# A change to a kernel

A Trainium2 kernel in raw Bass. Each change is traced through the code before it is run; then its result is given, and at the end why.

## The inputs

The reference program's inputs, by name, type and shape:

~~~text
L0_attn_x: float32 [2, 1024, 128]
L0_attn_Wqkv: float32 [128, 384]
L0_attn_Wo: float32 [128, 128]
L0_ffn_sg: float32 [352, 128]
L0_ffn_su: float32 [352, 128]
L0_ffn_sd: float32 [128, 352]
L0_ffn_rg: float32 [7, 352, 128]
L0_ffn_ru: float32 [7, 352, 128]
L0_ffn_rd: float32 [7, 128, 352]
L0_ffn_wr: float32 [7, 128]
L0_ffn_rb: float32 [7]
L1_attn_ln_gamma: float32 [128]
L1_attn_ln_beta: float32 [128]
L1_attn_W_qkv: float32 [384, 128]
L1_attn_b_qkv: float32 [384]
L1_attn_W_out: float32 [128, 128]
L1_attn_b_out: float32 [128]
L1_ffn_wq: float32 [128, 128]
L1_ffn_wk: float32 [128, 128]
L1_ffn_wv: float32 [128, 128]
L1_ffn_wp: float32 [128, 128]
L1_ffn_wo: float32 [128, 128]
L1_ffn_ln1_g: float32 [128]
L1_ffn_ln1_b: float32 [128]
L1_ffn_ln2_g: float32 [128]
L1_ffn_ln2_b: float32 [128]
L1_ffn_sel_w: float32 [128, 32]
L1_ffn_keys: float32 [32, 128, 128]
L1_ffn_values: float32 [32, 128, 128]
~~~

## The kernel

This version passes the check below. Parts that the changes do not touch are left out, as marked.

~~~python
from contextlib import ExitStack, contextmanager
import numpy as np
import concourse.bass as bass
from concourse import mybir
from concourse.alu_op_type import AluOpType as ALU
F32 = mybir.dt.float32
F32R = mybir.dt.float32r
BF16 = mybir.dt.bfloat16
ACT = mybir.ActivationFunctionType
AX = mybir.AxisListType
P = 128
NB, L = 2, 1024
H, DH = 16, 8
NH = NB * H
TT = NB * L // P
GT, GW = 4, 512
NG = TT // GT
QT = L // P
EPS = 1e-5
SCALE = DH ** -0.5
KR = 32
# ... lines 22 to 28 left out
SLOTS = 4
def tables():
# ... lines 31 to 35 left out
    rope = np.stack([np.cos(ang), np.sin(ang) * sign], 1).astype(np.float32)
    finv = (1.0 / 10000.0 ** (np.arange(0, P, 2, dtype=np.float32) / P)).astype(np.float32)
    fang = finv.astype(np.float64)[:, None] * t.astype(np.float64)[None, :]
    s, c = np.sin(fang), np.cos(fang)
    rel = np.stack([np.concatenate([s, c]), np.concatenate([c, c]), np.concatenate([s, -s])], 1)
    return rope, rel.astype(np.float32)
class Steps:
# ... lines 43 to 49 left out
    def settle(self):
        self.eng.wait_ge(self.sem, self.now())
# ... lines 52 to 59 left out
def two_layers(nc, A, out):
    with ExitStack() as ctx:
        def sb(name, shape, dt=F32):
            return ctx.enter_context(nc.sbuf_tensor(name, shape, dt))
        def two(name, shape):
            with nc.sbuf_tensor(name + "_r", shape, F32R) as rounded:
                pass
            return sb(name, shape), rounded
        def sem(name):
            return ctx.enter_context(nc.semaphore(name))
        PS = ctx.enter_context(nc.psum_tensor("PS", [P, 8, GW], F32))
        def bank(b, dt=F32):
            return PS[:, b, :] if dt == F32 else PS[:, b, :].bitcast(dt)
        q_stack = nc.dram_tensor("q_stack", [NH, KR, L], F32)
        k_stack = nc.dram_tensor("k_stack", [NH, KR, L], F32)
        w_stack = nc.dram_tensor("w_stack", [NH, KR, 2 * P], F32)
        o_dram = nc.dram_tensor("o_dram", [NH, 4, 32, 256], F32)
        g_dram = nc.dram_tensor("g_dram", [NE1, TT * P], F32)
# ... lines 78 to 90 stand in the diff
        Qs, Qs_r = two("Qs", [P, SLOTS, L])
        Ks, Ks_r = two("Ks", [P, SLOTS, L])
        Vt, Vt_r = two("Vt", [P, NH, QT, DH])
        Va = sb("Va", [P, SLOTS, QT, VC])
        M = sb("M", [P, SLOTS, QT])
# ... lines 96 to 106 stand in the diff
        Als = [Al[:, 0, :], Al[:, 1, :], BIG_r[:, L:2 * L], BIG_r[:, 3 * L:4 * L]]
        wpp = BIG_r[:, 1024:1024 + 4 * P].rearrange("p (j f) -> p j f", j=2)
        st = sb("st", [P, GT, 6])
        mv = sb("mv", [P, GT, 2])
        sd = sb("sd", [P, 2, GT])
        xn = sb("xn", [P, GT, P])
        xTs = sb("xTs", [P, GW])
        qk = sb("qk", [P, 2, GW])
        rt = sb("rt", [P, 2, GW])
        At, tA = qk, rt
        kin = [qk[:, 1, :], PR[:, 2, 0:GW]]
        hls = [sb("hl", [P, 2, 2, GW], F32R), PR_r[:, 0:2, :].rearrange("p a (b t) -> p a b t", b=2)]
        rs = sb("rs", [P, NB, P])
        atu = rope[:].rearrange("p a (b t) -> p a b t", b=2)
        atn = sb("atn", [P, 2, GW])
        lg, lg2 = (BIG[:, k * 1024:k * 1024 + TT * (NE1 + 8)].rearrange("p (t x) -> p t x", t=TT) for k in range(2))
        gate = BIG[:, 2048:2048 + TT * NE1].rearrange("p (t x) -> p t x", t=TT)
        GTs = BIG[0:NE1, 4096:4096 + TT * P]
        m8 = sb("m8", [P, TT, 8])
        rp = sb("rp", [P, TT, 8])
        sm = sb("sm", [P, 2, TT])
        nil = sb("nil", [P, 1])
        gb = [Qs[:].rearrange("p s t -> p (s t)")[:, k * TT * P:(k + 1) * TT * P] for k in range(2)] + \
            [Ks[:].rearrange("p s t -> p (s t)")[:, TT * P:2 * TT * P]]
        wg = Ks[:].rearrange("p s t -> p (s t)")[:, 0:4 * FI].rearrange("p (s a f) -> p s a f", s=2, a=2)
        wd = Ks[:].rearrange("p s t -> p (s t)")[:, 4 * FI:4 * FI + 6 * P].rearrange("p (s c f) -> p s c f", s=2, c=3)
        h0 = BIG[:, 0:3 * GW].rearrange("p (c t) -> p c t", c=3)
        h0p = BIG_r[:, 3 * GW:15 * GW].rearrange("p (r a c t) -> p r a c t", r=2, a=2, c=3)
        sg = SRC[:].rearrange("p t d -> p (t d)")[:, 0:3 * GW].rearrange("p (c t) -> p c t", c=3)
        xw = rt
        xwp = [t[:].rearrange("p (a t) -> p a t", a=2) for t in (Eh, El)]
# ... lines 138 to 145 left out
        hf, hhi, hlo = (t[:, 4 * k * GW:4 * (k + 1) * GW].rearrange("p (a t) -> p a t", a=4)
                        for k, t in enumerate((BIG, BIG_r, BIG_r)))
# ... lines 148 to 167 left out
        v_ready, s_done, max_done, mt_done, mt_copied = map(
            sem, "v_ready s_done max_done mt_done mt_copied".split())
        st_done, exp_done, pv_done, o_copied = map(
            sem, "st_done exp_done pv_done o_copied".split())
        pad_in, khi_ok, qhi_ok = map(sem, "pad_in khi_ok qhi_ok".split())
        ws_in = [sem(f"ws_in{s}") for s in range(SLOTS)]
        prep_ps, prep_mul, prep_add, prep_hi, prep_split = map(
            sem, "prep_ps prep_mul prep_add prep_hi prep_split".split())
# ... lines 176 to 186 left out
        block = ctx.enter_context(nc.Block())
# ... lines 188 to 198 left out
        TURN = [[0, 1], [4, 5]]
        FIRST = [2, 0, 4]
# ... lines 201 to 208 left out
        def _(e):
            start(e, "sp")
            x_t = A["x"].rearrange("(t p) d -> p t d", p=P)
            for g in range(NG):
                e.dma_start(X[:, GT * g:GT * g + GT, :], x_t[:, GT * g:GT * g + GT, :]).then_inc(x_in[g], 16)
                if g == 0:
                    e.dma_start(ident[:], A["ident"]).then_inc(w_in, 16)
                    e.dma_start(w_qkv[:, 0, :], A["w_qkv"][:, 0, :]).then_inc(w_in, 16)
            e.dma_start(rope[:], A["rope"]).then_inc(rope_in, 16)
# ... lines 218 to 225 left out
            def q_out(a, g):
# ... lines 227 to 231 left out
                d = q_stack[b * H:(b + 1) * H, :, half * GW:(half + 1) * GW]
# ... lines 233 to 235 left out
            def k_out(a, g):
# ... lines 237 to 241 left out
                d = k_stack[b * H:(b + 1) * H, :, half * GW:(half + 1) * GW]
# ... lines 243 to 252 left out
            def attention_in(k, b, half):
# ... lines 254 to 256 left out
                for n in range(2):
                    g, q = 2 * half + n, slice(n * 256, (n + 1) * 256)
                    e.dma_start(atu[:, half, 0, q], heads[:, g, 0:DH, :]).then_inc(at_in[half], 16)
                    e.dma_start(atu[:, half, 1, q], r_dram[b, :, g, :].unsqueeze(1).broadcast_to([H, DH, 256]))\
                        .then_inc(at_in[half], 16)
            def load_qk(n, s):
                for to, of in ((Qs_r, q_stack), (Ks_r, k_stack)):
                    for r in range(4):
                        e.dma_start(to[r * KR:(r + 1) * KR, s, :].bitcast(F32), of[bass.ds(n, 1)].rearrange("n r t -> (n r) t"))\
# ... lines 266 to 272 stand in the diff
                def max_rows(n, s):
                    e.wait_ge(mt_copied, HB + n + 1)
                    for r in range(2):
                        e.dma_start(Qs_r[r * KR + MROW:r * KR + MROW + 1, s, :].bitcast(F32), MT[:, s, :].bitcast(F32))\
                            .then_inc(m_in[s], 16)
                def store(n, s):
                    e.wait_ge(o_copied, HB + n + 1)
                    e.dma_start(o_dram[bass.ds(n, 1)].rearrange("n g c q -> (n g c) q"), Ob[:, s % 2, :])\
                        .then_inc(o_out[s % 2], 16)
                def position(n, s, ahead):
                    if ahead:
                        e.wait_ge(st_done, 1 + 16 * (HB + n))
# ... lines 285 to 305 left out
            def load_expert(k, x, s):
                if k == 0:
                    e.dma_start(wg[:, s, :, :], A["gu"][bass.ds(x, 1)].rearrange("x p a f -> (x p) a f"))\
                        .then_inc(ew_in[s], 16)
                    e.dma_start(wd[:, s, :, :], A["dn"][bass.ds(x, 1)].rearrange("x p c f -> (x p) c f"))\
# ... lines 311 to 314 left out
            def gates_out(k):
                for g in range(NG):
# ... lines 317 to 320 left out
                    e.dma_start(g_dram[:, g * GW:(g + 1) * GW], GTs[:, g * GW:(g + 1) * GW]).then_inc(gt_out, 16)
                e.wait_ge(gt_out, 16 * NG * (k + 1))
            def load_gate(x, s):
                e.dma_start(gb[s], g_dram[x:x + 1, :].broadcast_to([P, TT * P])).then_inc(gb_in[s], 16)
# ... lines 325 to 398 left out
        def _(e):
# ... lines 400 to 407 left out
            def front(f):
# ... lines 409 to 414 left out
                def project_out(g):
# ... lines 416 to 418 left out
                    if g == 1:
                        e.wait_ge(o_copied, NH * (a + 1))
# ... lines 421 to 455 left out
            def attention(a):
                HB = NH * a
                def scores(n, s, qt):
                    e.wait_ge(max_done, 8 * (HB + n) + qt + 1)
                    for kh in range(2):
                        rows_ = slice((2 + kh) * KR, (3 + kh) * KR)
                        m = e.matmul(bank(2 + 2 * (qt % 2) + kh), Qs_r[rows_, s, qt * P:(qt + 1) * P],
                                     Ks_r[rows_, s, kh * GW:(kh + 1) * GW], start=True, stop=True)
                    m.then_inc(s_done, 1)
                def max_row(n, s):
                    e.wait_ge(max_done, 2 + 8 * (HB + n) + 8)
                    e.wait_ge(exp_done, 16 * (HB + n - 1) + 4)
                    e.matmul(PS[0:QT, RING[1], 0:P], M[:, s, :], ident[:], start=True, stop=True).then_inc(mt_done, 1)
                def turned(n, s, x):
                    if x < 3:
                        e.wait_ge(exp_done, 16 * (HB + n) + (1, 2, 2)[x])
                    elif x == 6:
                        e.wait_ge(mt_copied, HB + n + (1 if isinstance(n, int) and n == NH - 1 else 2))
                    else:
                        e.wait_ge(exp_done, 2 + 16 * (HB + n) + (x - 1 if x in (4, 5) else x - 2))
                    rows_ = slice(x % 2 * KR, (x % 2 + 1) * KR)
                    kt, qh = x // 2, x % 2
                    e.matmul(bank(RING[(x if x < 4 else x + 1) % 3]), Ks_r[rows_, s, kt * P:(kt + 1) * P],
                             Qs_r[rows_, s, qh * GW:(qh + 1) * GW], start=True, stop=True).then_inc(st_done, 1)
                def values(n, s, kt):
                    e.wait_ge(exp_done, 2 + 16 * (HB + n) + 2 * kt + 2)
                    if kt == 0:
                        e.wait_ge(v_ready, HB + n + 1)
                        if not (isinstance(n, int) and HB + n == 0):
                            e.wait_ge(o_copied, HB + n)
                    for g in range(4):
                        m = e.matmul(PS[32 * g:32 * g + VC, 6, 0:256], Va[:, s, kt, :],
                                     PR[:, kt % 4, g * 256:(g + 1) * 256], start=(kt == 0), stop=(kt == QT - 1))
                    m.then_inc(pv_done, 1)
                def position(n, block, s, first=False, ahead=True, rows_next=True):
                    s2 = (s + 2) % SLOTS
                    e.wait_ge(m_in[s], 32 * (NH // SLOTS * a + block + 1))
                    for kt in range(QT):
                        if ahead:
                            if kt == 0:
                                e.wait_ge(qk_in[s2], 128 * (NH // SLOTS * a + block + (s >= 2) + 1))
                            scores(n + 2, s2, kt)
                        turned(n, s, 2 * kt)
                        turned(n, s, 2 * kt + 1)
                        if kt < 2 and not first:
                            values(n - 1, (s - 1) % SLOTS, QT - 2 + kt)
                        if kt == 1 and rows_next:
                            max_row(n + 1, (s + 1) % SLOTS)
                        if kt == 3:
                            values(n, s, 0)
                        if kt >= 3:
                            values(n, s, kt - 2)
# ... lines 508 to 513 left out
                for n in range(2):
                    e.wait_ge(qk_in[n], 128 * (NH // SLOTS * a + 1))
                    for qt in range(QT):
                        scores(n, n, qt)
                        if n == 1 and qt == 1:
                            e.wait_ge(max_done, 2 + 8 * HB + 8)
                            e.matmul(PS[0:QT, RING[1], 0:P], M[:, 0, :], ident[:], start=True, stop=True)\
                                .then_inc(mt_done, 1)
                e.wait_ge(mt_copied, HB + 1)
                position(0, 0, 0, first=True)
                with e.Fori(0, NH // SLOTS - 1) as i:
                    for s in range(1, SLOTS + 1):
                        position(SLOTS * i + s, i + s // SLOTS, s % SLOTS)
                for s in range(1, SLOTS):
                    position(NH - SLOTS + s, NH // SLOTS - 1, s, ahead=s < 2, rows_next=s < 3)
                for kt in range(QT - 2, QT):
                    values(NH - 1, SLOTS - 1, kt)
            def relative_attention():
                HB = 2 * NH
                def prep(n, s, p, block):
# ... lines 534 to 557 stand in the diff
                        e.wait_ge(exp_done, 2 + 16 * (HB + n) + 2 * (kt - 2) + qh + 1)
# ... lines 559 to 604 stand in the diff
                    prep(0, 0, p, 0)
# ... lines 606 to 626 stand in the diff
                    e.matmul(bank(b), acc[:, 0, 0:P], acc[:, 0, :], start=True, stop=True, skip_group_check=True)
            def three(out, w, h, start):
                for n, (a, b) in enumerate(((0, 1), (1, 0), (0, 0))):
                    m = e.matmul(out, w[a], h[b], start=start and n == 0, stop=n == 2 or not start,
                                 skip_group_check=not start)
                return m
            def experts0():
                zero_acc(0)
                x_parts = (XTh, XTl)
                def down(v, par, tg, c):
                    lo, w = FCH[c]
                    e.wait_ge(lo_ok, 3 * v + c + 1)
                    m = three(bank(4 + tg), [wdp[0:w, par, r, c, :] for r in range(2)],
# ... lines 640 to 642 left out
                def up(place, par, tg, c, k):
                    lo, w = FCH[c]
                    h = [xwp[r][:, tg % 2, :] for r in range(2)] if k else \
                        [x_parts[r][:, tg * GW:(tg + 1) * GW] for r in range(2)]
                    three(PS[0:w, (6 * tg + place) % 4, :], [wgp[par][:, r, k, lo:lo + w] for r in range(2)], h, True)\
                        .then_inc([g_ps, u_ps][k], 1)
                def unit(x, par, tg, first, last):
# ... lines 650 to 657 left out
                    before = not (first and tg == 0)
                    if before:
# ... lines 660 to 663 left out
                    if before:
# ... lines 665 to 683 left out
            def experts1():
                zero_acc(1)
                def values(s, tg):
                    three(bank(4 + tg), [wsp[:, s, 1, r, :] for r in range(2)], (hhi[:, tg, :], hlo[:, tg, :]), False)\
                        .then_inc(val_ok, 1)
# ... lines 689 to 736 left out
        def _(e):
# ... lines 738 to 743 left out
            def layernorm(src, dst, before, done):
# ... lines 745 to 750 left out
                e.tensor_scalar(sd[:, 0, :], mv[:, :, 1], EPS, None, ALU.add).then_inc(var_ok, 1)
# ... lines 752 to 754 left out
                e.wait_ge(xT_ok, before)
# ... lines 756 to 808 left out
            def project(f, a2, g):
# ... lines 810 to 813 left out
                if f == 0:
# ... lines 815 to 820 left out
                    e.tensor_tensor(k_in, rt[:, 0, :], rt[:, 1, :], ALU.add).then_inc(kin_ok, 1)
# ... lines 822 to 827 left out
                    e.tensor_tensor(qk[:, 0, :], rt[:, 0, :], rt[:, 1, :], ALU.add).then_inc(qin_ok, 1)
# ... lines 829 to 837 left out
                if f > 0:
                    e.wait_ge(khi_ok, 4 * a2 + g + 1)
                    hi, lo = hls[g % 2][:, 1, 0, :].bitcast(F32), hls[g % 2][:, 1, 1, :]
                    if f == 2:
                        e.scalar_tensor_tensor(lo, bank(3), cols[:, 3:4], hi, ALU.add, ALU.subtract).then_inc(kin_ok, 1)
                    else:
                        e.tensor_tensor(lo, bank(3), hi, ALU.subtract).then_inc(kin_ok, 1)
                    e.wait_ge(qhi_ok, 4 * a2 + g + 1)
                    hi, lo = hls[g % 2][:, 0, 0, :].bitcast(F32), hls[g % 2][:, 0, 1, :]
                    if f == 2:
                        e.scalar_tensor_tensor(lo, bank(1), cols[:, 2:3], hi, ALU.add, ALU.subtract).then_inc(qin_ok, 1)
                    else:
                        e.scalar_tensor_tensor(lo, bank(1), SCALE, hi, ALU.mult, ALU.subtract).then_inc(qin_ok, 1)
# ... lines 851 to 853 left out
            def route(f):
# ... lines 855 to 896 left out
                own.settle()
                g0 = gate[:, :, 0:ne] if m else gate[:, :, 1:ne + 1]
                own(e.tensor_tensor(g0, val, lg2[:, :, 0:ne], ALU.subtract))
                own.settle()
                if not m:
                    own(e.tensor_reduce(sm[:, 0, :], g0, AX.X, ALU.add))
                    own.settle()
                    own(e.reciprocal(sm[:, 1, :], sm[:, 0, :]))
                    own.settle()
                    own(e.tensor_tensor(g0, g0, each(sm[:, 1, :]), ALU.mult))
                    own.settle()
                e.sem_inc(gate_ok, 1)
                for g in range(0, NG, 2):
                    e.wait_ge(gtp_ok, NG * m + g + 1)
                    e.tensor_copy(GTs[:, g * GW:(g + 1) * GW], PS[0:NE1, g, :]).then_inc(gt_ok, 1)
                e.wait_ge(gt_ok, 2 * (1 + m))
            def attention(a):
                HB = NH * a
                if a == 0:
                    e.wait_ge(c_in, 16 * N_CONST)
                    e.sem_inc(max_done, 2)
                def row_max(n, s, qt):
                    e.wait_ge(s_done, 8 * (HB + n) + qt + 1)
                    e.tensor_reduce(M[:, s, qt:qt + 1], PS[:, 2 + 2 * (qt % 2):4 + 2 * (qt % 2), :]
                                    .rearrange("p a b -> p (a b)"), AX.X, ALU.max, negate=True).then_inc(max_done, 1)
                with e.Fori(0, NH // SLOTS) as i:
                    for s in range(SLOTS):
                        for qt in range(QT):
                            row_max(SLOTS * i + s, s, qt)
                row_sums(a, 0)
            def relative_attention():
                HB = 2 * NH
                def prep(n, s, p):
                    e.wait_ge(prep_ps, 4 * n + p + 1)
                    e.wait_ge(prep_add, 2 * n + p // 2)
                    e.tensor_tensor(tA[:, p % 2, :], bank(7), rel[:, p % 2, (p // 2) * GW:(p // 2 + 1) * GW],
                                    ALU.mult).then_inc(prep_mul, 1)
                def row_max(n, s, qt, bk=2):
                    e.wait_ge(s_done, 8 * (HB + n) + qt + 1)
# ... lines 936 to 946 stand in the diff
                    for half in range(2):
                        for p in range(2 * half, 2 * half + 2):
                            prep(n + 1, n + 1, p)
                        for qt in range(4 * half, 4 * half + 4):
                            row_max(n, n, qt, FIRST[(QT * n + qt) % 3])
                position(0, 0)
                with e.Fori(0, NH // SLOTS - 1) as i:
                    for s in range(1, SLOTS + 1):
                        position(SLOTS * i + s, s % SLOTS)
                position(NH - 3, 1, prepare=False)
# ... lines 957 to 959 left out
            def experts0():
# ... lines 961 to 966 left out
                def gated(v, x, par, tg, k):
# ... lines 968 to 970 left out
                    e.tensor_tensor(xw[:, tg % 2, :], XT[:, tg * GW:(tg + 1) * GW], gb[par][:, tg * GW:(tg + 1) * GW],
                                    ALU.mult).then_inc(xw_ok, 1)
                def unit(x, par, tg, k, last):
# ... lines 974 to 979 left out
                    for c, (lo, w) in enumerate(FCH):
# ... lines 981 to 983 left out
                        e.tensor_tensor(h0[0:w, c, :], PS[0:w, (6 * tg + [2, 3, 5][c]) % 4, :], sg[0:w, c, :],
# ... lines 985 to 997 left out
            def experts1():
# ... lines 999 to 1003 left out
                def unit(x, tg):
# ... lines 1005 to 1009 left out
                    if tg < 2:
                        if x > 0:
                            e.wait_ge(hlo_ok, 2 * (x - 1) + tg + 1)
                        e.scalar_tensor_tensor(hf[:, tg, :], bank(tg), 0.0, gate_, ALU.max, ALU.mult).then_inc(hf_ok, 1)
                    else:
                        e.scalar_tensor_tensor(bank(tg), bank(tg), 0.0, gate_, ALU.max, ALU.mult).then_inc(hf_ok, 1)
# ... lines 1016 to 1023 left out
            def back(k):
                e.wait_ge([dn_ok, val_ok][k], NG * [NE0, NE1][k])
                for g in range(NG):
                    e.tensor_copy(acc[:, g, :], bank(4 + g)).then_inc(acc_ok, 1)
            def back_in(k, g):
                e.wait_ge(wo_ok, [4, 16][k] + g + 1)
                xg = X[:, GT * g:GT * g + GT, :].rearrange("p t d -> p (t d)")
                e.tensor_tensor(xg, xg, bank(BACK[g]), ALU.add).then_inc(xres, 1)
# ... lines 1032 to 1050 left out
        def _(e):
            start(e, "act")
            norms = [0]
            def front(f):
                a2 = {0: 0, 2: 1, 3: 2}.get(f)
                def projected(g):
# ... lines 1057 to 1060 left out
                    if f == 0:
                        e.wait_ge(kin_ok, g + 1)
                        e.wait_ge(stk_out[half], 16 * TERMS * (g // 2))
                        e.activation(hls[g % 2][:, 1, 0, :], kin[half], ACT.Copy).then_inc(khi_ok, 1)
                        e.wait_ge(qin_ok, g + 1)
                        e.wait_ge(stq_out[half], 16 * TERMS * (g // 2))
                        e.activation(hls[g % 2][:, 0, 0, :], qk[:, 0, :], ACT.Copy).then_inc(qhi_ok, 1)
                    else:
                        e.wait_ge(proj_ok, pr + 1)
                        e.wait_ge(stk_out[half], 16 * TERMS * (2 * a2 + g // 2))
                        if f == 2:
                            e.activation(hls[g % 2][:, 1, 0, :], bank(3), ACT.Identity, bias=cols[:, 3:4]).then_inc(khi_ok, 1)
                        else:
                            e.activation(hls[g % 2][:, 1, 0, :], bank(3), ACT.Copy).then_inc(khi_ok, 1)
                        e.wait_ge(proj_ok, pr + 2)
                        e.wait_ge(stq_out[half], 16 * TERMS * (2 * a2 + g // 2))
                        if f == 2:
                            e.activation(hls[g % 2][:, 0, 0, :], bank(1), ACT.Identity, bias=cols[:, 2:3]).then_inc(qhi_ok, 1)
                        else:
                            e.activation(hls[g % 2][:, 0, 0, :], bank(1), ACT.Copy, scale=SCALE).then_inc(qhi_ok, 1)
# ... lines 1081 to 1086 left out
                for g in range(NG):
# ... lines 1088 to 1095 left out
                    if f < 2:
                        e.activation(xTs[:], bank(0), ACT.Copy).then_inc(xs_ok, 1)
                    else:
                        c = {2: 0, 3: 4, 4: 6}[f]
                        e.activation(xTs[:], bank(0), ACT.Identity, scale=cols[:, c:c + 1],
                                     bias=cols[:, c + 1:c + 2]).then_inc(xs_ok, 1)
# ... lines 1102 to 1109 left out
                if f in (1, 4):
                    for g in range(1, NG, 2):
                        e.wait_ge(gtp_ok, NG * (f // 4) + g + 1)
                        e.activation(GTs[:, g * GW:(g + 1) * GW], PS[0:NE1, g, :], ACT.Copy).then_inc(gt_ok_a, 1)
# ... lines 1114 to 1118 left out
            def attention(a):
                HB = NH * a
                def evacuate(n, s, pairs):
                    e.wait_ge(pv_done, 4 + 8 * (HB + n + 1))
                    e.wait_ge(o_out[s % 2], 1 + 16 * (16 * a + pairs))
                    e.activation(Ob[:, s % 2, :], PS[:, 6, 0:256], ACT.Copy).then_inc(o_copied, 1)
                def max_copy(n, s):
                    e.wait_ge(mt_done, HB + n + 1)
                    e.activation(MT[:, s, :], PS[0:QT, RING[1], 0:P], ACT.Copy).then_inc(mt_copied, 1)
                def position(n, s, pairs, first=False, rows_next=True):
                    for x in range(16):
                        kt, qh = x // 2, x % 2
                        if x == 4:
                            if not first:
                                evacuate(n - 1, (s - 1) % SLOTS, pairs)
                            if rows_next:
                                max_copy(n + 1, (s + 1) % SLOTS)
                        e.wait_ge(st_done, 1 + 16 * (HB + n) + x + 1)
                        if qh == 0:
                            e.wait_ge(pv_done, 8 * (HB + n) + kt + 1)
                        e.activation(PR[:, kt % 4, qh * GW:(qh + 1) * GW], bank(RING[(x if x < 4 else x + 1) % 3]),
                                     ACT.Exp, scale=SCALE).then_inc(exp_done, 1)
# ... lines 1141 to 1143 left out
                position(0, 0, 0, first=True)
                with e.Fori(0, NH // SLOTS - 1) as i:
                    for s in range(1, SLOTS + 1):
                        position(SLOTS * i + s, s % SLOTS, 2 * i + (s - 1) // 2)
                for s in range(1, SLOTS):
                    position(NH - SLOTS + s, s, NH // 2 - 2 + (s - 1) // 2, rows_next=s < 3)
                evacuate(NH - 1, 3, NH // 2 - 1)
            def relative_attention():
                HB = 2 * NH
                def evacuate(n, s, pairs):
                    e.wait_ge(pv_done, 4 + 8 * (HB + n + 1))
                    e.wait_ge(o_out[s % 2], 1 + 16 * (16 * 2 + pairs))
# ... lines 1156 to 1162 stand in the diff
                def position(n, s, pairs, first=False, prepare=True, rows_next=True):
                    for kt in range(QT):
                        for qh in range(2):
                            e.wait_ge(st_done, 1 + 16 * (HB + n) + 2 * kt + qh + 1)
                            if qh == 0:
# ... lines 1168 to 1179 stand in the diff
                stacks_stored(2)
                high(2, 2, 0)
                max_copy(0, 0)
                high(2, 2, 1)
                position(0, 0, 0, first=True)
                with e.Fori(0, NH // SLOTS - 1) as i:
                    for s in range(1, SLOTS + 1):
                        position(SLOTS * i + s, s % SLOTS, 2 * i + (s - 1) // 2)
                for s in range(1, SLOTS):
                    position(NH - SLOTS + s, s, NH // 2 - 2 + (s - 1) // 2, prepare=False, rows_next=s < 3)
                evacuate(NH - 1, 3, NH // 2 - 1)
            def experts0():
                def high(v, tg, c):
                    w = FCH[c][1]
                    e.wait_ge(h_ok, 3 * v + c + 1)
                    e.wait_ge(dn_ok, count(v - 1))
                    e.activation(h0p[0:w, 0, tg % 2, c, :], h0[0:w, c, :], ACT.Copy).then_inc(hi_ok, 1)
                def high_x(v, tg):
                    e.wait_ge(xw_ok, v + 1)
                    e.wait_ge(u_ps, count(3 * v - 3))
                    e.activation(xwp[0][:, tg % 2, :], xw[:, tg % 2, :], ACT.Copy).then_inc(xhi_ok, 1)
                def weights(x, par, k):
                    e.wait_ge(ew_in[par], 32 * (k + 1))
                    e.wait_ge(dn_ok, count(NG * (x - 1)))
                    e.activation(wgp[par][:, 0], wg[:, par], ACT.Copy)
                    e.activation(wdp[:, par, 0], wd[:, par], ACT.Copy).then_inc(whi_ok, 1)
                def unit(x, tg, first, last, par, k):
                    v = NG * x + tg
                    def gate(c):
# ... lines 1209 to 1211 left out
                        e.activation(sg[0:w, c, :], PS[0:w, (6 * tg + [0, 1, 4][c]) % 4, :], ACT.Silu).then_inc(sg_ok, 1)
                    gate(0)
                    if not (first and tg == 0):
                        high(v - 1, (tg - 1) % NG, 2)
# ... lines 1216 to 1218 left out
                    high(v, tg, 0)
# ... lines 1220 to 1234 left out
            def experts1():
                def high(v, tg):
                    e.wait_ge(hf_ok, v + 1)
                    if not (isinstance(v, int) and v < NG):
                        e.wait_ge(val_ok, v - NG + 1)
                    e.activation(hhi[:, tg, :], hf[:, tg, :] if tg < 2 else bank(tg), ACT.Copy).then_inc(hhi_ok, 1)
                def weights(x, s, k):
# ... lines 1242 to 1244 left out
                    e.activation(wsp[:, s, :, 0, :], we[:, s % 2], ACT.Copy).then_inc(whi_ok, 1)
# ... lines 1246 to 1264 left out
            for k, run in enumerate(plan):
                run()
                meet(e, "act", k + 1)
        @block.gpsimd
        def _(e):
# ... lines 1270 to 1272 left out
            own.settle()
            own(e.memset(Va[:, :, :, DH:DH + 1], 1.0))
            own.settle()
            def copy(dst, src):
# ... lines 1277 to 1279 left out
                return e.tensor_tensor(dst, src, zeros.broadcast_to(list(src.shape)), ALU.add)
            def front(f):
                def residual(g):
# ... lines 1283 to 1285 left out
                    e.wait_ge(src_ok, 4 * (f - 2) + g + 1)
                    ins = e.tensor_tensor(xg, xg, SRC[:, GT * g:GT * g + GT, :], ALU.add)
                    if f == 2:
                        own(ins)
                        own.settle()
                        ins = e.tensor_tensor(xg, xg, rows[:, 1, :].unsqueeze(1).broadcast_to([P, GT, P]), ALU.add)
                    ins.then_inc(xadd_ok, 1)
                if f == 3:
# ... lines 1294 to 1299 stand in the diff
                    residual(g + 1)
                    if f == 0:
                        e.wait_ge(khi_ok, g + 1)
                        e.tensor_tensor(hls[g % 2][:, 1, 1, :], kin[g % 2], hls[g % 2][:, 1, 0, :].bitcast(F32), ALU.subtract)\
                            .then_inc(split_k, 1)
                        e.wait_ge(qhi_ok, g + 1)
                        e.tensor_tensor(hls[g % 2][:, 0, 1, :], qk[:, 0, :], hls[g % 2][:, 0, 0, :].bitcast(F32), ALU.subtract)\
                            .then_inc(split_q, 1)
                    elif f in (1, 4):
                        e.wait_ge(xs_ok, 4 * f + g + 1)
                        cols_ = slice(g * GW, (g + 1) * GW)
                        if f == 1:
                            own(copy(XT[:, cols_], xTs[:]))
                        own(copy(XTh[:, cols_], xTs[:]))
                        own.settle()
# ... lines 1315 to 1318 left out
            def value_slot(n, s, ready):
                copy(Va[:, s, :, 0:DH], Vt[:, bass.ds(n, 1), :, :].rearrange("p n k d -> p (n k) d"))\
# ... lines 1321 to 1331 left out
            def relative_attention():
                HB = 2 * NH
                def add(n, s, h):
                    e.wait_ge(prep_mul, 4 * n + 2 * h + 2)
                    e.tensor_tensor(At[:, h, :], tA[:, 0, :], tA[:, 1, :], ALU.add).then_inc(prep_add, 1)
                    e.wait_ge(prep_hi, 2 * n + h + 1)
                    e.tensor_tensor(Als[s][:, h * GW:(h + 1) * GW], At[:, h, :],
                                    Ahs[s][:, h * GW:(h + 1) * GW].bitcast(F32), ALU.subtract).then_inc(prep_split, 1)
# ... lines 1340 to 1354 left out
            def experts0():
# ... lines 1356 to 1364 left out
                def unit(x, tg, first, last):
                    v = NG * x + tg
                    if not (first and tg == 0):
# ... lines 1368 to 1397 left out
                    for s in range(SLOTS):
                        expert(SLOTS * i + s, s)
                for s in range(SLOTS):
                    expert(NE1 - SLOTS + s, s, s >= SLOTS - 2)
            plan = [lambda: front(0), lambda: attention(0), lambda: front(1), experts0, lambda: front(2),
                    lambda: attention(1), lambda: front(3), relative_attention, lambda: front(4), experts1]
            for k, run in enumerate(plan):
                run()
# ... lines 1406 to 1412 stand in the diff
}
def layout(i):
    i = {k: np.asarray(v) for k, v in i.items()}
    half = DH // 2
    swap = np.arange(P).reshape(H, 2, half)[:, ::-1].reshape(-1)
    w0 = i["L0_attn_Wqkv"]
    q0, k0, v0 = w0[:, 0:P], w0[:, P:2 * P], w0[:, 2 * P:3 * P]
    w1 = i["L1_attn_W_qkv"].T
    q1, k1, v1 = w1[:, 0:P], w1[:, P:2 * P], w1[:, 2 * P:3 * P]
    q2, k2, v2 = i["L1_ffn_wq"], i["L1_ffn_wk"], i["L1_ffn_wv"]
    w_qkv = np.stack([np.concatenate([q0, q0[:, swap], k0, k0[:, swap], v0], 1),
                      np.concatenate([q1, q1, k1, k1, v1], 1),
                      np.concatenate([q2, q2, k2, k2, v2], 1)], 1)
# ... lines 1426 to 1432 stand in the diff
    w_rt0 = np.zeros((P, 8), np.float32)
    w_rt0[:, 0:NE0 - 1] = i["L0_ffn_wr"].T
    gate = np.concatenate([i["L0_ffn_sg"][None], i["L0_ffn_rg"]])
    up = np.concatenate([i["L0_ffn_su"][None], i["L0_ffn_ru"]])
    down = np.concatenate([i["L0_ffn_sd"][None], i["L0_ffn_rd"]])
    gu = np.stack([gate.transpose(0, 2, 1), up.transpose(0, 2, 1)], 2)
    dn = np.zeros((NE0, P, 3, P), np.float32)
    for c, (lo, w) in enumerate(FCH):
        dn[:, 0:w, c, :] = down[:, :, lo:lo + w].transpose(0, 2, 1)
    kv = np.stack([i["L1_ffn_keys"], i["L1_ffn_values"]], 2)
    wpT = i["L1_ffn_wp"].T
    swapped = np.concatenate([np.arange(P // 2, P), np.arange(P // 2)])
    rope, rel = tables()
    pad = np.zeros((2, KR - MROW, L), np.float32)
    pad[1, 0] = 1.0
    return {
        "x": i["L0_attn_x"].reshape(TT * P, P), "ident": np.eye(P, dtype=np.float32),
        "w_qkv": w_qkv, "rope": rope, "w_out": w_out, "cols": cols, "rows": rows, "rel": rel, "w_rt0": w_rt0,
        "w_rt1": i["L1_ffn_sel_w"],
        "wpT": np.concatenate([wpT, wpT[:, swapped]], 1), "pad": pad,
        "gu": gu, "dn": dn, "kv": kv,
    }
def kernel(**inputs):
    import concourse.bacc as bacc
    from concourse.bass_utils import run_bass_kernel_spmd
    arrays = {f"in_{k}": np.ascontiguousarray(v) for k, v in layout(inputs).items()}
# ... lines 1459 to 1463 left out
    out = nc.dram_tensor("out", [TT * P, P], F32, kind="ExternalOutput").ap()
    two_layers(nc, A, out)
    r = run_bass_kernel_spmd(nc, [arrays], core_ids=[0])
    return np.asarray(r.results[0]["out"]).reshape(NB, L, P)
~~~

## The check

Each version is built for the chip and then run in the instruction-level simulator with its race detector on. The run must end, and the outputs must be finite and agree with the reference within bounds. A version can fail by a data race, a semaphore race, a deadlock, NaN or inf, wrong values, a read of memory that it has not written, or a refusal by the build. The simulator fills memory that was never written with NaN and refuses most reads of bytes that still belong to an earlier tile.

## Change 1, to the kernel above

~~~diff
--- before.py
+++ after.py
@@ -78,13 +78,13 @@
         r_dram = nc.dram_tensor("r_dram", [NB, H, 4, 256], F32)
         X = sb("X", [P, TT, P])
         SRC = sb("SRC", [P, TT, P])
-        XT = sb("XT", [P, TT * P])
+        XT, XT_r = two("XT", [P, TT * P])
         ident = sb("ident", [P, P])
         w_qkv = sb("w_qkv", [P, 3, 5 * P])
         w_out = sb("w_out", [P, 3, P])
         rope, rope_r = two("rope", [P, 2, L])
         rel = sb("rel", [P, 2, L])
-        cols = sb("cols", [P, 8])
+        cols = sb("cols", [P, 9])
         rows = sb("rows", [P, 3, P])
         w_rt0 = sb("w_rt0", [P, 8])
         w_rt1 = sb("w_rt1", [P, NE1])
@@ -96,11 +96,13 @@
         MT = sb("MT", [QT, SLOTS, P], F32R)
         PR, PR_r = two("PR", [P, 4, L])
         Ob = sb("Ob", [P, 2, 256])
-        Ws, Ws_r = two("Ws", [KR, SLOTS, 2 * P])
+        Ws, Ws_r = two("Ws", [P, SLOTS, 2 * P])
+        WROW = slice(2 * KR, 3 * KR)
         Ah = sb("Ah", [P, 2, L], F32R)
         Al = sb("Al", [P, 2, L], F32R)
         Eh = sb("Eh", [P, L], F32R)
         El = sb("El", [P, L], F32R)
+        E4 = XT_r[:, 0:L]
         BIG, BIG_r = two("BIG", [P, 2 * QT * 4 * P])
         wp32 = BIG[:, 0:2 * P]
         Ahs = [Ah[:, 0, :], Ah[:, 1, :], BIG_r[:, 0:L], BIG_r[:, 2 * L:3 * L]]
@@ -266,7 +268,7 @@
                             .then_inc(qk_in[s], 16)
             def load_rel(n, s):
                 load_qk(n, s)
-                e.dma_start(Ws_r[:, s, :].bitcast(F32), w_stack[bass.ds(n, 1)].rearrange("n r t -> (n r) t")).then_inc(ws_in[s], 16)
+                e.dma_start(Ws_r[WROW, s, :].bitcast(F32), w_stack[bass.ds(n, 1)].rearrange("n r t -> (n r) t")).then_inc(ws_in[s], 16)
             def attention(a):
                 HB = NH * a
                 load = load_rel if a == 2 else load_qk
@@ -534,24 +536,31 @@
                     if p == 0:
                         e.wait_ge(qk_in[s], 128 * (2 * NH // SLOTS + block + 1))
                         e.wait_ge(ws_in[s], 16 * (block + 1))
-                    if p == 0 and not (isinstance(n, int) and n < 3):
-                        e.wait_ge(mt_copied, HB + n - 1)
                     e.wait_ge(prep_mul, 4 * n + p)
-                    e.matmul(bank(7), Ws_r[:, s, (p % 2) * P:(p % 2 + 1) * P],
-                             Qs_r[0:KR, s, (p // 2) * GW:(p // 2 + 1) * GW], start=True, stop=True)\
+                    e.matmul(bank(7), Ws_r[WROW, s, (p % 2) * P:(p % 2 + 1) * P],
+                             Qs_r[WROW, s, (p // 2) * GW:(p // 2 + 1) * GW], start=True, stop=True)\
                         .then_inc(prep_ps, 1)
-                def stack_scores(n, s, qt, bk=2):
-                    e.wait_ge(max_done, 2 + 8 * (HB + n) + qt - (2 if isinstance(n, int) and n < 2 else 0))
+                def stack_scores(n, s, qt):
+                    e.wait_ge(max_done, 2 + 8 * (HB + n) + qt)
                     for kh in range(2):
                         rows_ = slice((2 + kh) * KR, (3 + kh) * KR)
-                        e.matmul(bank(bk + kh), Qs_r[rows_, s, qt * P:(qt + 1) * P],
+                        e.matmul(bank(2 + kh), Qs_r[rows_, s, qt * P:(qt + 1) * P],
                                  Ks_r[rows_, s, kh * GW:(kh + 1) * GW], start=True, stop=False)
-                def scores(n, s, qt, bk=2):
+                def scores(n, s, qt):
                     if qt % 4 == 0:
                         e.wait_ge(prep_split, 2 * n + qt // 4 + 1)
                     for kh in range(2):
-                        m = e.matmul(bank(bk + kh), Ahs[s][:, qt * P:(qt + 1) * P], Eh[:, kh * GW:(kh + 1) * GW],
+                        m = e.matmul(bank(2 + kh), Ahs[s][:, qt * P:(qt + 1) * P], Eh[:, kh * GW:(kh + 1) * GW],
                                      start=False, stop=True)
+                    m.then_inc(s_done, 1)
+                def scores4(n, s, qt, bk, before):
+                    e.wait_ge(max_done, 2 + 8 * (HB + n) + qt - before)
+                    if qt % 4 == 0:
+                        e.wait_ge(prep_split, 2 * n + qt // 4 + 1)
+                    for q, k, first in ((Qs_r[:, s, :], Ks_r[:, s, :], True), (Ahs[s], E4, False)):
+                        for kh in range(2):
+                            m = e.matmul(bank(bk + kh), q[:, qt * P:(qt + 1) * P], k[:, kh * GW:(kh + 1) * GW],
+                                         start=first, stop=not first)
                     m.then_inc(s_done, 1)
                 def stack_turned(n, s, kt):
                     for qh in range(2):
@@ -559,46 +568,54 @@
                         rows_ = slice(qh * KR, (qh + 1) * KR)
                         e.matmul(bank(TURN[kt % 2][qh]), Ks_r[rows_, s, kt * P:(kt + 1) * P],
                                  Qs_r[rows_, s, qh * GW:(qh + 1) * GW], start=True, stop=False)
-                def turned(n, s, kt):
-                    for qh in range(2):
-                        for k, (a_part, e_part) in enumerate(((Ahs, El), (Als, Eh), (Ahs, Eh))):
-                            m = e.matmul(bank(TURN[kt % 2][qh]), e_part[:, kt * P:(kt + 1) * P],
-                                         a_part[s][:, qh * GW:(qh + 1) * GW], start=False, stop=(k == 2))
-                        m.then_inc(st_done, 1)
-                def values(n, s, kt):
+                def turned(n, s, kt, qh):
+                    for k, (a_part, e_part) in enumerate(((Ahs, El), (Als, Eh), (Ahs, Eh))):
+                        m = e.matmul(bank(TURN[kt % 2][qh]), e_part[:, kt * P:(kt + 1) * P],
+                                     a_part[s][:, qh * GW:(qh + 1) * GW], start=False, stop=(k == 2))
+                    m.then_inc(st_done, 1)
+                def values(n, s, kt, rows_next=True):
                     e.wait_ge(exp_done, 2 + 16 * (HB + n) + 2 * kt + 2)
                     if kt == 0:
                         e.wait_ge(v_ready, HB + n + 1)
                         e.wait_ge(o_copied, HB + n)
+                        e.wait_ge(mt_copied, HB + n + 1 + rows_next)
                     for g in range(4):
                         m = e.matmul(PS[32 * g:32 * g + VC, 6, 0:256], Va[:, s, kt, :],
                                      PR[:, kt % 4, g * 256:(g + 1) * 256], start=(kt == 0), stop=(kt == QT - 1))
                     m.then_inc(pv_done, 1)
-                def max_row(n, s, preps):
+                def max_row(n, s, copied):
                     e.wait_ge(max_done, 2 + 8 * (HB + n) + 8)
-                    e.wait_ge(prep_mul, preps)
-                    e.matmul(PS[0:QT, 7, 0:P], M[:, s, :], ident[:], start=True, stop=True).then_inc(mt_done, 1)
+                    e.wait_ge(o_copied, HB + copied)
+                    e.matmul(PS[0:QT, 6, 256:256 + P], M[:, s, :], ident[:], start=True, stop=True,
+                             skip_group_check=True).then_inc(mt_done, 1)
                 def position(n, block, s, first=False, ahead=True, prepare=True, rows_next=True):
                     s2, s3 = (s + 2) % SLOTS, (s + 3) % SLOTS
                     if first:
                         e.wait_ge(max_done, 2 + 8 * HB + 2 * QT)
                     e.wait_ge(m_in[s], 32 * (2 * NH // SLOTS + block + 1))
-                    for kt in range(QT):
+                    for c in range(QT // 2):
+                        kt = 2 * c
                         stack_turned(n, s, kt)
                         if ahead:
                             stack_scores(n + 2, s2, kt)
-                        if prepare and 2 <= kt < 6:
-                            prep(n + 3, s3, kt - 2, block + (s >= 1))
+                        stack_turned(n, s, kt + 1)
+                        if prepare:
+                            prep(n + 3, s3, c, block + (s >= 1))
                         if ahead:
                             scores(n + 2, s2, kt)
-                        turned(n, s, kt)
-                        if kt == 0:
-                            if not first:
-                                values(n - 1, (s - 1) % SLOTS, QT - 1)
-                        else:
-                            values(n, s, kt - 1)
-                        if kt == 1 and rows_next:
-                            max_row(n + 1, (s + 1) % SLOTS, 4 * (n + 3) if prepare else 4 * NH)
+                        turned(n, s, kt, 0)
+                        if c == 1 and rows_next:
+                            max_row(n + 1, (s + 1) % SLOTS, n)
+                        turned(n, s, kt, 1)
+                        turned(n, s, kt + 1, 0)
+                        if ahead:
+                            scores4(n + 2, s2, kt + 1, 2, 0)
+                        turned(n, s, kt + 1, 1)
+                        for k in range(kt - 2, kt):
+                            if k >= 0:
+                                values(n, s, k, rows_next)
+                            elif not first:
+                                values(n - 1, (s - 1) % SLOTS, QT + k)
                 products_read(12)
                 e.wait_ge(table_split, 1)
                 for p in range(4):
@@ -606,21 +623,19 @@
                 for n in range(2):
                     for half in range(2):
                         for p in range(2 * half, 2 * half + 2):
-                            if n == 1 and p == 2:
-                                e.wait_ge(mt_copied, HB + 1)
                             prep(n + 1, n + 1, p, 0)
                         for qt in range(4 * half, 4 * half + 4):
-                            stack_scores(n, n, qt, FIRST[(QT * n + qt) % 3])
-                            scores(n, n, qt, FIRST[(QT * n + qt) % 3])
+                            scores4(n, n, qt, FIRST[(QT * n + qt) % 3], 2)
                             if n == 1 and qt == 1:
-                                max_row(0, 0, 10)
+                                max_row(0, 0, 0)
                 position(0, 0, 0, first=True)
                 with e.Fori(0, NH // SLOTS - 1) as i:
                     for s in range(1, SLOTS + 1):
                         position(SLOTS * i + s, i + s // SLOTS, s % SLOTS)
                 for s in range(1, SLOTS):
                     position(NH - SLOTS + s, NH // SLOTS - 1, s, ahead=s < 2, prepare=False, rows_next=s < 3)
-                values(NH - 1, SLOTS - 1, QT - 1)
+                for kt in range(QT - 2, QT):
+                    values(NH - 1, SLOTS - 1, kt)
             def zero_acc(k):
                 e.wait_ge(acc_zero, k + 1)
                 for b in range(4, 8):
@@ -936,11 +951,12 @@
                     e.tensor_reduce(M[:, s, qt:qt + 1], PS[:, bk:bk + 2, :].rearrange("p a b -> p (a b)"), AX.X,
                                     ALU.max, negate=True).then_inc(max_done, 1)
                 def position(n, s, ahead=True, prepare=True):
-                    for kt in range(QT):
+                    for c in range(QT // 2):
+                        if prepare:
+                            prep(n + 3, (s + 3) % SLOTS, c)
                         if ahead:
-                            row_max(n + 2, (s + 2) % SLOTS, kt)
-                        if prepare and 2 <= kt < 6:
-                            prep(n + 3, (s + 3) % SLOTS, kt - 2)
+                            row_max(n + 2, (s + 2) % SLOTS, 2 * c)
+                            row_max(n + 2, (s + 2) % SLOTS, 2 * c + 1)
                 for p in range(4):
                     prep(0, 0, p)
                 for n in range(2):
@@ -1156,7 +1172,8 @@
                     e.activation(Ob[:, s % 2, :], PS[:, 6, 0:256], ACT.Copy).then_inc(o_copied, 1)
                 def max_copy(n, s):
                     e.wait_ge(mt_done, HB + n + 1)
-                    e.activation(MT[:, s, :], PS[0:QT, 7, 0:P], ACT.Copy).then_inc(mt_copied, 1)
+                    scale = 0.25 if isinstance(n, int) and n < 2 else cols[0:QT, 8:9]
+                    e.activation(MT[:, s, :], PS[0:QT, 6, 256:256 + P], ACT.Identity, scale=scale).then_inc(mt_copied, 1)
                 def high(n, s, h):
                     e.wait_ge(prep_add, 2 * n + h + 1)
                     e.activation(Ahs[s][:, h * GW:(h + 1) * GW], At[:, h, :], ACT.Copy).then_inc(prep_hi, 1)
@@ -1168,12 +1185,12 @@
                                 e.wait_ge(pv_done, 8 * (HB + n) + kt + 1)
                             e.activation(PR[:, kt % 4, qh * GW:(qh + 1) * GW], bank(TURN[kt % 2][qh]), ACT.Exp)\
                                 .then_inc(exp_done, 1)
-                        if kt == 0 and not first:
+                        if kt == 1 and not first:
                             evacuate(n - 1, (s - 1) % SLOTS, pairs)
                         if kt == 1 and rows_next:
                             max_copy(n + 1, (s + 1) % SLOTS)
-                        if prepare and kt in (4, 6):
-                            high(n + 3, (s + 3) % SLOTS, kt // 2 - 2)
+                        if prepare and kt in (4, 7):
+                            high(n + 3, (s + 3) % SLOTS, int(kt == 7))
                 for n in range(2):
                     for h in range(2):
                         high(n, n, h)
@@ -1294,6 +1311,10 @@
                     e.wait_ge(table_in, 16)
                     own(copy(Eh[:], PR[:, 3, :]))
                     own.settle()
+                    own(e.tensor_tensor(E4, Eh[:].bitcast(F32), Eh[:].bitcast(F32), ALU.add))
+                    own.settle()
+                    own(e.tensor_tensor(E4, E4.bitcast(F32), E4.bitcast(F32), ALU.add))
+                    own.settle()
                     e.tensor_tensor(El[:], PR[:, 3, :], Eh[:].bitcast(F32), ALU.subtract).then_inc(table_split, 1)
                 residual(0)
                 for g in range(NG):
@@ -1406,7 +1427,7 @@
                 meet(e, "pool", k + 1)
 SHAPES = {
     "x": ([TT * P, P], F32), "ident": ([P, P], F32), "w_qkv": ([P, 3, 5 * P], F32),
-    "rope": ([P, 2, L], F32), "w_out": ([P, 3, P], F32), "cols": ([P, 8], F32), "rows": ([P, 3, P], F32),
+    "rope": ([P, 2, L], F32), "w_out": ([P, 3, P], F32), "cols": ([P, 9], F32), "rows": ([P, 3, P], F32),
     "rel": ([P, 3, L], F32), "w_rt0": ([P, 8], F32), "w_rt1": ([P, NE1], F32),
     "wpT": ([P, 2 * P], F32), "pad": ([2, KR - MROW, L], F32),
     "gu": ([NE0, P, 2, FI], F32), "dn": ([NE0, P, 3, P], F32), "kv": ([NE1, P, 2, P], F32),
@@ -1426,7 +1447,8 @@
     w_out = np.stack([i["L0_attn_Wo"], i["L1_attn_W_out"].T, i["L1_ffn_wo"]], 1)
     b1 = i["L1_attn_b_qkv"]
     cols = np.stack([i["L1_attn_ln_gamma"], i["L1_attn_ln_beta"], b1[0:P], b1[P:2 * P],
-                     i["L1_ffn_ln1_g"], i["L1_ffn_ln1_b"], i["L1_ffn_ln2_g"], i["L1_ffn_ln2_b"]], 1)
+                     i["L1_ffn_ln1_g"], i["L1_ffn_ln1_b"], i["L1_ffn_ln2_g"], i["L1_ffn_ln2_b"],
+                     np.where(np.arange(P) % 2, 0.25, 1.0).astype(np.float32)], 1)
     rb = np.zeros(P, np.float32)
     rb[0:NE0 - 1] = i["L0_ffn_rb"]
     rows = np.broadcast_to(np.stack([b1[2 * P:3 * P], i["L1_attn_b_out"], rb])[None], (P, 3, P))
~~~

### Trace

1. Diff hunks, in order.
- Allocation: XT becomes an F32/F32R pair, cols gets a 9th column, Ws spans 128 partitions with `WROW` = 64:96, and `E4 = XT_r[:, 0:L]`.
- SP: the Ws load lands in rows 64:96.
- PE: prep drops a `mt_copied` wait and reads `WROW`. New `scores4` (K=128). `turned` is split by qh. `values` gains a `mt_copied` wait. `max_row` moves from bank 7 to bank 6 columns 256:384. `position` goes by kt pairs.
- DVE: prep and row_max reordered.
- ACT: `max_copy` reads bank 6 with a scale; evacuate moves to kt 1, the second high to kt 7.
- Pool: builds E4 in front(3).
- Host: cols shape and data.

2. Storage. The allocator reserves bytes on all partitions, so Ws does not grow; cols grows by 4 bytes. `two` frees the F32R tensor before allocating the F32 one, so XT_r shares XT's bytes. Matmul operands in prep both start at partition 64, a legal row group.

3. E4: who writes it first? Pool writes `E4 = Eh + Eh`, settles, then `E4 + E4` = 4·Eh in place, settles, then increments `table_split` on El. PE waits `table_split, 1` before any scores4. The output dtype is F32R, as for Eh. The printed XT users are front(1) and experts0, phases earlier, with `meet` between phases. Aliases in lines 138 to 145 are not printed.

4. Does scores4 compute a known multiple? `load_qk` loads the same 32 stack rows into all four groups, so K=128 yields 4·q·k, and Ah·E4 gives 4 times the relative term. Group rows at MROW hold K = 1 and Q = pad, which is 0, until `max_rows` writes groups 0 and 1. That DMA for item n+2 waits `mt_copied` HB+n+3, which follows all eight row maxima of n+2 and so all its scores4 reads. The sum is a clean factor of 4.

5. Is the factor undone? Items 0 and 1 use scores4 for every qt and take scale 0.25. Later items use it for odd qt only; MT's partition is qt, and `cols[0:QT, 8:9]` is 1, 0.25, 1, 0.25 and so on. In position(0) the call is max_copy(1), a Python int, so 0.25. In the loop's first trip n+1 is symbolic and equals 2, so cols. The tail items 30 and 31 are ints above 1, so cols. An error here would be a large shift, but all cases agree. cols is loaded early and was already read by ACT in front(2).

6. Bank 6 sharing: can a `first_mm` of max_row destroy an open sum? The Trainium skill's PSUM page says it clears bits over the bank in the written quadrants. In position n, values(n-1,6) and (n-1,7) run at c=0, max_row(n+1) in c=1, values(n,0) and (n,1) at the end of c=1. The group of n-1 is closed and that of n is not begun.

7. Bank collisions with ACT. max_row waits `o_copied` HB+n, hence evacuate(n-1) has read the bank. values(n,0) waits `mt_copied` HB+n+2, hence max_copy(n+1) has read it. Does max_row(1) collide with max_copy(0)? Position 0 first waits `m_in[0]`, whose DMA waited `mt_copied` HB+1. For later n, values(n-1,0) already waited max_copy(n). At n=31 rows_next is false and the target is HB+32, the total. The sum with a bool resembles the existing `block + (s >= 2) + 1`.

8. Deadlock in c=1. ACT, position n: exp kt 0, exp kt 1, evacuate(n-1), max_copy(n+1). Exp kt 1 needs both turned of kt 1, from c=0. Evacuate needs values(n-1,7), also c=0. PE's stack_turned(n,3) needs exp kt 1, ahead of evacuate. max_row then sees o_copied, max_copy sees mt_done, and values(n,0) proceeds. No cycle.

9. PR slots. ACT waits `pv_done` 8(HB+n)+kt+1; with base 4+8(HB+n), exp kt requires values up to kt-4. kt 0 needs values(n-1,4), done at c=3 of n-1; kt 3 needs (n-1,7) from c=0; kt 4 and 5 need (n,0) and (n,1) from c=1; kt 6 and 7 need (n,2) and (n,3) from c=2. PE's c=3 stack_turned(6) and (7) need exps 4 and 5. values(n,4) and (n,5) need exps 4 and 5. The final values 6 and 7 follow the loop, then evacuate(31). All counts close.

10. prep at c=0 rather than kt 2: does its load depend on anything later? Prep(n+3) waits qk_in and ws_in. SP's position starts with `e.wait_ge(st_done, 1 + 16 * (HB + n))`, satisfied by position n-1's last turned, and this guards reuse of slot n-1. The order of the remaining SP calls is not printed; the leading wait fits the load coming first, before max_rows, which would need c=1. The printed lines show no cycle.

11. The prep chain. DVE: p0, row maxima 0,1; p1, maxima 2,3; p2, 4,5; p3, 6,7. PE has p = c before the scores of 2c and 2c+1, the same order. p2 on DVE needs `prep_add` from p0 and p1; Pool adds without ACT, then waits prep_hi at ACT kt 4. Second add needs p3 (PE c=3, before turned 6), and high at kt 7 needs that add. Next position's p0 needs both adds. prep_split for item n+2 was completed in position n-1 by kt 7, before scores qt 0 and 4 of position n need it. The removed mt_copied wait protected bank 7 from max_copy, which no longer reads it; bank 7 reuse is kept by `prep_mul, 4 * n + p`.

12. Score banks. In steady state both kinds use banks 2 and 3; each waits `max_done` through qt-1. The first two items rotate through bank pairs 2, 0, 4 with `before=2`, so tile qt-3 is read. Position 0 waits all 16 maxima before banks 0, 1, 4, 5 are taken by turned. stack_scores(2c) stays open only across writes in banks 4, 5 and 7. stack_turned's `2 * (kt - 2) + qh + 1` covers reuse two kt back, including the pair issue. st_done order stays kt 0, 1 then kt+1 0, 1.

13. Forecast. No certain fault was found. The riskiest new access is max_row in bank 6 beside the values sums and ACT's reads; `e.wait_ge(o_copied, HB + copied)` together with `e.wait_ge(mt_copied, HB + n + 1 + rows_next)` closes it. Remaining doubt lies in possible unprinted aliases of XT and the unprinted SP and Pool orders. The version is expected to pass.

Verdict before the run: it passes the check (chance of passing: 80 in 100).

### Result

The version passed the check. It also gave the right result on a Trainium2 chip.

## Why change 1 passed

A near version failed with a data race:

~~~text
PsumBankConflict: PSUM bank conflict (core 0): PE WRITE(PS) and the earlier Activation READ(PS) both use PSUM bank 6, partitions 0-31, and nothing orders them: the earlier instruction is Activation instruction #1479 and engine PE is only synchronized with Activation instructions through #1478.
Prior Instruction I-10996 : ACT Activation wait:S[mt_done]>=66 out=[dt.float32r@MT_set+128:[[512, 8], [1, 128]]] in=[dt.float32@PS_set+3328:[[4096, 8], [1, 128]], 0, 0.25, 0] func=ActivationFunctionType.Identity  update:S[mt_copied]++1
[cut]
~~~

From that version to this one (the hunks that bear on the fault; one other is left out):

~~~diff
--- before.py
+++ after.py
@@ -574,16 +574,17 @@
                                      a_part[s][:, qh * GW:(qh + 1) * GW], start=False, stop=(k == 2))
                     m.then_inc(st_done, 1)
-                def values(n, s, kt):
+                def values(n, s, kt, rows_next=True):
                     e.wait_ge(exp_done, 2 + 16 * (HB + n) + 2 * kt + 2)
                     if kt == 0:
                         e.wait_ge(v_ready, HB + n + 1)
                         e.wait_ge(o_copied, HB + n)
+                        e.wait_ge(mt_copied, HB + n + 1 + rows_next)
                     for g in range(4):
                         m = e.matmul(PS[32 * g:32 * g + VC, 6, 0:256], Va[:, s, kt, :],
                                      PR[:, kt % 4, g * 256:(g + 1) * 256], start=(kt == 0), stop=(kt == QT - 1))
                     m.then_inc(pv_done, 1)
-                def max_row(n, s):
+                def max_row(n, s, copied):
                     e.wait_ge(max_done, 2 + 8 * (HB + n) + 8)
-                    e.wait_ge(mt_copied, HB + n)
+                    e.wait_ge(o_copied, HB + copied)
                     e.matmul(PS[0:QT, 6, 256:256 + P], M[:, s, :], ident[:], start=True, stop=True,
                              skip_group_check=True).then_inc(mt_done, 1)
@@ -603,6 +604,8 @@
                         if ahead:
                             scores(n + 2, s2, kt)
-                        for qh in range(2):
-                            turned(n, s, kt, qh)
+                        turned(n, s, kt, 0)
+                        if c == 1 and rows_next:
+                            max_row(n + 1, (s + 1) % SLOTS, n)
+                        turned(n, s, kt, 1)
                         turned(n, s, kt + 1, 0)
                         if ahead:
@@ -611,9 +614,7 @@
                         for k in range(kt - 2, kt):
                             if k >= 0:
-                                values(n, s, k)
+                                values(n, s, k, rows_next)
                             elif not first:
                                 values(n - 1, (s - 1) % SLOTS, QT + k)
-                        if c == 0 and rows_next:
-                            max_row(n + 1, (s + 1) % SLOTS)
                 products_read(12)
                 e.wait_ge(table_split, 1)
~~~

The easiest place to break is PSUM bank 6. It now holds the `values` sums in columns 0 to 255 and the transposed maxima in columns 256 to 383, and ACT reads both. Separate columns do not help: the Trainium skill's PSUM page says two engines must be kept apart by bank and 32-partition quadrant, and the message names bank 6, partitions 0-31, as its unit.

In the near version the prior access waits `S[mt_done]>=66`. With HB = 64 that is `max_copy(1, ...)`, reading column 256 on. The PE instruction is cut off; it is likely `values(0, 0, 0)`. The next `max_row`, for item 2, waited there for `mt_copied` 66, which this copy itself supplies. `values(0, 0, 0)` waited only on `exp_done`, `v_ready` and `o_copied` 64. In position 0 the second exp of kt 1 directly precedes the copy on ACT, which fits PE being synchronised through #1478 and not #1479.

`e.wait_ge(mt_copied, HB + n + 1 + rows_next)` now asks for 66 before that write. The reverse pair, `max_row` against the evacuation of item n-1, is held by `e.wait_ge(o_copied, HB + copied)`. The near version lacked that wait too, but no message shows that pair failing. The near version on a chip: not run.

The trace in hindsight. The forecast was right. Step 7 decided it: it names both ACT reads of bank 6 and the two waits that order PE's writes after them, and its target HB+n+2 gives 66 for item 0, the copy named in the near version's message. Step 6 settles the accumulation side and step 8 shows that the waits close no cycle. Step 10 rested on SP calls that are left out, and step 3 on alias lines that are not printed. The simulator pass shows no fault there in that run, and the chip run separately gave the right result.

To carry over. When a change moves a small PSUM result into a bank that another accumulation uses, check that every matmul write there waits for each ACT read of that bank and quadrant, even at other columns.
